# A change to a kernel

A Trainium2 kernel in raw Bass. Each change is traced through the code before it is run; then its result is given, and at the end why.

## The inputs

From the reference program:

~~~python
kernel_name = 'mk_gnn_resnorm_d2_gnn_r8_7e2000'
~~~

The reference program's inputs, by name, type and shape:

~~~text
x: float32 [12500, 256]
src: int32 [200000]
dst: int32 [200000]
edge_attr_4: float32 [200000, 4]
edge_attr_8: float32 [200000, 8]
L0_gnn_W: float32 [256, 256]
L0_gnn_att_src: float32 [4, 64]
L0_gnn_att_dst: float32 [4, 64]
L0_gnn_bias: float32 [256]
L0_gnn_skip_W: float32 [256, 256]
L1_gnn_w1_s: float32 [64, 64]
L1_gnn_w1_v: float32 [64, 64]
L1_gnn_wsc_s: float32 [64, 64]
L1_gnn_wsc_v: float32 [64, 64]
L1_gnn_w2_s: float32 [128, 64]
L1_gnn_w2_v: float32 [128, 64]
L1_gnn_fc_w1: float32 [8, 64]
L1_gnn_fc_w2: float32 [64, 64]
L1_gnn_fc_w3: float32 [64, 256]
L1_gnn_g_s: float32 [64]
L1_gnn_g_v: float32 [64]
~~~

## The kernel

This version passes the check below. Parts that the changes do not touch are left out, as marked.

~~~python
from contextlib import ExitStack
import numpy as np
import concourse.bass as bass
from concourse import mybir
F32 = mybir.dt.float32
BF16 = mybir.dt.bfloat16
I32 = mybir.dt.int32
U16 = mybir.dt.uint16
ALU = mybir.AluOpType
ACT = mybir.ActivationFunctionType
AX = mybir.AxisListType
RMAX = bass.bass_isa.ReduceOp.max
ds = bass.ds
P = 128
NO_NODE = 1 << 20
GROUP = 4
PAIR = 2
CHUNK = 7
TURN = 4
TURN_D = 8
def sizes(n_nodes, n_edges):
    nb = -(-n_nodes // (P * 2 * CHUNK)) * 2 * CHUNK
    ew = -(-n_edges // P)
    t = -(-(ew + nb - 1) // P) * P
    return nb, nb * P, ew, t
def wait(eng, s, value):
    if not (isinstance(value, int) and value <= 0):
        eng.wait_ge(s, value)
def wait_apart(eng, s, value):
    if not (isinstance(value, int) and value <= 0):
        eng.wait_ge(s, value)
        eng.nop(nofuse=True)
def landed(g, slot, dmas=1):
    return dmas * (16 // TURN * g + 16 - 16 // TURN * slot)
def steps(eng, n, lead, tail, step, turn=TURN):
    first, last = 2 * turn, (n - lead) // turn * turn
    for g in range(-lead, first):
        step(g, g % turn, lambda v: 0 <= v < n)
    with eng.Fori(first // turn, last // turn) as i:
        for slot in range(turn):
            step(i * turn + slot, slot, lambda v: True)
    for g in range(last, n + tail):
        step(g, g % turn, lambda v: 0 <= v < n)
# ... lines 44 to 56 left out
def kernel_body(nc, x, xT, edges_sd, window_ends, ea8, ea4, W, WT, att_src, att_dst, bias, skip_W,
                                w1_s, w1_v, wsc_s, wsc_v, w2_s, w2_v, fc_w1, fc_w2, fc_w3, g_s, g_v, out,
                                n_nodes, n_edges):
    NB, NP, EW, T = sizes(n_nodes, n_edges)
    D = x.shape[1]
    H, C = att_src.shape
    MUL = w1_s.shape[0]
    NBAS = fc_w1.shape[0]
    HW = D + H
    WR = D + 4
    OR = D + 1
    NG, NU, NC = T // GROUP, T // PAIR, T // P
    NQ = -(-NC // 4)
    SLOPE, EPS = 0.2, 1e-5
# ... lines 71 to 73 left out
    def dram(name, shape, dt):
        return nc.dram_tensor(name, shape, dt).ap()
    h_tab = dram("h_tab", [NP, HW], F32)
    w_tab = dram("w_tab", [T * P, WR], F32)
    ot_tab = dram("ot_tab", [NG, P, GROUP * P], BF16)
    src_tab = dram("src_tab", [T, P], U16)
    x1_tab = dram("x1_tab", [NP, D], F32)
    ZERO = -(-(NP + P) // (NG * 32))
    part = [dram(f"part{k}", [NG * 32 * ZERO, OR], F32) for k in range(GROUP)]
    with ExitStack() as ctx:
        def sb(name, shape, dt=F32):
            return ctx.enter_context(nc.sbuf_tensor(name, shape, dt))
        def sem(name):
            return ctx.enter_context(nc.semaphore(name))
        def sems(prefix, names):
            return [sem(f"{prefix}_{n}") for n in names.split()]
        PS = ctx.enter_context(nc.psum_tensor("PS", [P, 8, 512], F32))
# ... lines 91 to 109 left out
        BIG = NB * 3 * D // 2
        big = sb("big", [P, BIG])
        ACC = BIG - NB * HW
        TABLES = 2 * EW + 2 * T + 4 * NC * P
        assert ACC * NB >= 0 and TABLES <= NB * HW and (3 * D // 2 - HW) * NB <= ACC
        acc = big[:, ACC:].rearrange("p (b d) -> p b d", d=HW)
        y3 = big[:, :].bitcast(BF16).rearrange("p (b i d) -> p b i d", i=3, d=D)
        tables = big[:, ACC:]
        ARENA = 10152
# ... lines 119 to 121 left out
        def cut_of(name, where, limit, n, at=None):
            at = used.get(name, 0) if at is None else at
            used[name] = at + n
            assert used[name] <= limit, (name, used[name], limit)
            return where[:, at:at + n]
        def cut(n, new_stage=False):
            return cut_of("arena", arena, ARENA, n, 0 if new_stage else None)
        def cut_b(n, new_stage=False):
            return cut_of("arena", arena, ARENA, n, B_KEPT if new_stage else None)
        def cut_a(n, new_stage=False):
            return cut_of("big", big, ACC, n, 0 if new_stage else None)
# ... lines 133 to 135 left out
        at = 2 * EW + 2 * T
        sd_in = tables[:, at:at + 2 * NC * P].bitcast(I32).rearrange("p (c w e) -> p c w e", c=NC, w=2)
        sd_f = tables[:, at + 2 * NC * P:at + 4 * NC * P].rearrange("p (c w e) -> p c w e", c=NC, w=2)
        src_u = tables[:, at:at + NC * P // 2].bitcast(U16).rearrange("p (c e) -> p c e", c=NC)
        x_in = cut_a(4 * CHUNK * P, True).rearrange("p (s k n) -> p s k n", s=2, k=2)
        h_out = cut_a(2 * CHUNK * HW).rearrange("p (s k d) -> p s k d", s=2, k=CHUNK)
        bounds = cut_a(2)
        cnt = cut_a(8)
        two = cut_a(33)
        b128 = cut_a(NC)
        tile_col = cut_a(NC)
        wcol = cut_a(NC).bitcast(I32)
        skw = cut(2 * D, True).rearrange("p (k n) -> p k n", k=2)
        brow = cut(D)
        wm = cut(2 * P).rearrange("p (k u) -> p k u", k=2)
        ones = cut(P)
        pself = cut(NB * H).rearrange("p (b h) -> p b h", h=H)
        rden = cut(NB * H).rearrange("p (b h) -> p b h", h=H)
        B_KEPT = used["arena"]
        iota_n = cut(P)
        zeros = cut(ZERO * OR)[0:32, :]
        fc1 = cut(P)[0:2 * NBAS, :]
        fc2 = cut(P)
        fc3 = cut(D)
        ac3 = cut(NB * 3 * H).bitcast(BF16).rearrange("p (b i h) -> p b i h", i=3, h=2 * H)
        dloc = cut(T // 2).bitcast(BF16)
        eat = cut(TURN * 2 * P).rearrange("p (s e) -> p s e", s=TURN)
        t1, t2, h1, h2 = (cut(2 * 2 * P).rearrange("p (s e) -> p s e", s=2) for _ in range(4))
        sh = cut(TURN * GROUP * 4).rearrange("p (s k d) -> p s k d", s=TURN, k=GROUP)
        own_h = cut(D)
        upper = cut_a(P)
        Wx = cut_a(2 * (D + 2 * H)).rearrange("p (k n) -> p k n", k=2)
        WTs = cut_a(2 * D).rearrange("p (k n) -> p k n", k=2)
        att = cut_a(4 * H).rearrange("p (k n) -> p k n", k=2)
        logits = cut_a(NB * 3 * H).rearrange("p (b h) -> p b h", h=3 * H)
        lt = cut_a(NB * 2 * H).rearrange("p (b h) -> p b h", h=2 * H)
        m_buf = cut_a(HW + (H + 1) * P)
        m_row = m_buf[:, 0:HW]
        m_val = m_buf[:, HW:HW + H * P].rearrange("p (h e) -> p h e", h=H)
        m_out = m_buf[:, HW + H * P:HW + (H + 1) * P]
        m_idx = cut_a(1).bitcast(I32)
        m_dst = cut_a(1)
        m_red = cut_a(H)
        hg = cut_a(TURN * GROUP * HW, True).rearrange("p (s k d) -> p s k d", s=TURN, k=GROUP)
        oh = cut_a(TURN * GROUP * P).rearrange("p (s k n) -> p s k n", s=TURN, k=GROUP)
        ots = cut_a(TURN * GROUP * P // 2).bitcast(BF16).rearrange("p (s k e) -> p s k e", s=TURN, k=GROUP)
        wst = cut_a(TURN * GROUP * WR).rearrange("p (s k d) -> p s k d", s=TURN, k=GROUP)
        otp = PS[:, 0, 0:GROUP * P // 2].bitcast(BF16).rearrange("p (k e) -> p k e", k=GROUP)
        sidx = cut_a(TURN * GROUP).bitcast(I32).rearrange("p (s k) -> p s k", s=TURN)
        za = cut_a(2 * GROUP * H).rearrange("p (s k h) -> p s k h", s=2, k=GROUP)
        ad = cut_a(4 * GROUP * H).rearrange("p (s k h) -> p s k h", s=2, k=GROUP)
        zb = cut_a(2 * GROUP * H).rearrange("p (s k h) -> p s k h", s=2, k=GROUP)
        b_x = cut_b(TURN * D, True).rearrange("p (s d) -> p s d", s=TURN)
        b_xT = cut_b(TURN * 2 * P).rearrange("p (s k n) -> p s k n", s=TURN, k=2)
        b_v = cut_b(TURN * D).rearrange("p (s d) -> p s d", s=TURN)
        b_e = cut_b(TURN * D).rearrange("p (s d) -> p s d", s=TURN)
        b_x1 = cut_b(TURN * D).rearrange("p (s d) -> p s d", s=TURN)
        b_x1T = cut_b(TURN * 2 * P).rearrange("p (s k n) -> p s k n", s=TURN, k=2)
        b_r = cut_b(TURN * D).rearrange("p (s d) -> p s d", s=TURN)
        SKIP_BANK, B_T_BANK, Y_MAP_BANK = (0, 1), 2, (3, 4)
        stat = sb("stat", [P, TURN, 6])
        mv = sb("mv", [P, TURN, 4])
        wt = cut(TURN * PAIR * WR, True).rearrange("p (s k d) -> p s k d", s=TURN, k=PAIR)
        c_ot = cut(2 * GROUP * P // 2).bitcast(BF16).rearrange("p (s k e) -> p s k e", s=2, k=GROUP)
        mid = cut(2 * PAIR * 6 * MUL).rearrange("p (s k c u) -> p s k c u", s=2, k=PAIR, c=6)
        midT = cut(PAIR * 3 * P).rearrange("p (k c e) -> p k c e", k=PAIR, c=3)
        o_sb = cut(2 * PAIR * D).rearrange("p (s k d) -> p s k d", s=2, k=PAIR)
        same = cut(TURN * PAIR * P).rearrange("p (s k e) -> p s k e", s=TURN, k=PAIR)
        o_cmb = cut(TURN * PAIR * OR).rearrange("p (s k d) -> p s k d", s=TURN, k=PAIR)
        evs = cut(PAIR * 3 * MUL).rearrange("p (k d u) -> p k d u", k=PAIR, d=3)
        c_src = cut(GROUP * P // 2).bitcast(U16)
        turned = cut(PAIR * 3 * MUL).rearrange("p (k d u) -> p k d u", k=PAIR, d=3)
        evt = cut(PAIR * MUL).rearrange("p (k u) -> p k u", k=PAIR)
        c_d = sb("c_d", [P, TURN, PAIR])
        c_idx = sb("c_idx", [P, TURN, PAIR], I32)
        c_sh = sb("c_sh", [P, TURN, PAIR, 3])
        Y_BANK, T_BANK, V_BANK, SUM_BANK, S_BANK, COUNT_BANK = (0, 1), (2, 3), 4, 5, 6, 7
        o_s = PS[:, S_BANK, 0:PAIR * MUL].rearrange("p (k u) -> p k u", k=PAIR)
        o_v = PS[:, V_BANK, :].rearrange("p (k j u) -> p k j u", k=PAIR, j=4)
        summed = PS[:, SUM_BANK, :].rearrange("p (k d) -> p k d", k=PAIR)
        counts = PS[:, COUNT_BANK, 0:PAIR * 2].rearrange("p (k c) -> p k c", k=PAIR)
        c_num = sb("c_num", [P, TURN, PAIR, 2])
        d_p = cut_a(TURN * GROUP * OR, True).rearrange("p (s k d) -> p s k d", s=TURN, k=GROUP)
        d_x = cut(TURN_D * D, True).rearrange("p (s d) -> p s d", s=TURN_D)
        d_xT = cut(2 * 2 * P).rearrange("p (s k n) -> p s k n", s=2, k=2)
        d_sc = cut(2 * D).rearrange("p (s d) -> p s d", s=2)
        d_o = cut(TURN * D).rearrange("p (s d) -> p s d", s=TURN)
        d_q = cut(2 * D).rearrange("p (s d) -> p s d", s=2)
        d_z = cut(TURN_D * D).rearrange("p (s d) -> p s d", s=TURN_D)
        d_out = cut(TURN * D).rearrange("p (s d) -> p s d", s=TURN)
        d_sq = sb("d_sq", [P, TURN, 2])
        d_pk = sb("d_pk", [P, TURN, 4])
        d_pw = sb("d_pw", [P, TURN, 4])
        d_nm = sb("d_nm", [P, TURN, 1])
        DEG, MS, VAR = slice(0, 1), slice(1, 3), slice(3, 4)
        TAB_BANK, D_T_BANK, SC_BANK = (0, 1, 2, 3), 4, (5, 6)
        (s_iota, s_zeroed, s_const, s_watt_in, s_w, s_scaled, s_ends, s_tab, s_tabp, s_win, s_watt, s_hwatt) = sems(
# ... lines 233 to 237 left out
        s_hps, s_hev, s_sdin, s_sdf, s_sdst, s_sdp, s_sdT, s_amax, s_gmax, s_lg, s_self, s_acc0, s_dl = sems(
            "s", "hps hev sdin sdf sdst sdp sdT amax gmax lg self acc0 dl")
        (s_idx, s_oh, s_otp, s_ots, s_ad, s_z, s_p, s_msg, s_agg, s_acc, s_f1, s_t1, s_h1, s_f2, s_t2, s_h2, s_f3,
         s_wev) = sems("a", "idx oh otp ots ad z p msg agg acc f1 t1 h1 f2 t2 h2 f3 wev")
        slots = "0 1 2 3"
        s_ownin, s_ownp, s_own = sems("a_own", "in p sum")
        s_hg, s_otst, s_ea, s_sh, s_wst = (sems(f"a_{n}", slots) for n in ("hg", "otst", "ea", "sh", "wst"))
        (s_rden, s_bsum, s_bskip, s_bv, s_bm, s_be, s_belu, s_bs, s_bmv, s_brstd, s_bx1, s_bxp, s_bxT, s_by,
         s_bout, s_br, s_bmid, s_blo) = sems(
            "b", "rden sum skip v m e elu s mv rstd x1 xp xT y out r mid lo")
        s_bin, s_bst = sems("b_in", slots), sems("b_st", slots)
        (s_cy, s_csh, s_csame, s_cix, s_cpr, s_cmid, s_ccnt, s_cnum, s_cmt, s_cmT, s_co, s_cos, s_cov, s_cturn, s_csum, s_ccmb) = sems(
            "c", "y sh same ix pr mid cnt num mt mT o os ov turn sum cmb")
        s_cw, s_add = sems("c_w", slots), sems("c_add", slots)
        s_cin, s_cpa = sems("c_in", "0 1"), sems("c_pa", "0 1")
        (s_dadd, s_dsum, s_dxp, s_dxT, s_dmap, s_dsc, s_dpk, s_dpw, s_do, s_dsq, s_dn, s_dz, s_dmv, s_dnm, s_dout) = sems(
            "d", "add sum xp xT map sc pk pw o sq n z mv nm out")
        s_din, s_dst = sems("d_in", slots), sems("d_st", slots)
        block = ctx.enter_context(nc.Block())
        TAB_WINDOWS, TAB_STEPS = 5, 8
        SD_PARTS = 2
        LG_PARTS, LG_SELF = 10, 13
        HUGE, RANGE = 1e30, 60.0
        IN_RANGE = "both rows are clamped to their range where they are built"
        N_W_ATT = 2 + 2 * H
        N_W = 2 + 8 + 5 + 2 * 6 + 4
        NCH = NB // CHUNK
        xv = xT.rearrange("(k p) n -> p k n", p=P)
        x1b = x1_tab.rearrange("(b p) d -> b p d", p=P)
        def one(v, i):
            return v[ds(i, 1)].rearrange("o p d -> (o p) d")
        def when_wide(eng):
            eng.wait_ge(s_flag, 1)
            return eng.If(eng.value_load(wide[:, :], min_val=0, max_val=1) > 0)
        def numbers(eng, row, at, n, below):
            return nc.values_load_multi_w_load_instructions(row[:, ds(at, n)], engines=(eng.engine,), min_val=0,
                                                            max_val=below - 1,
                                                            skip_runtime_bounds_check_because=IN_RANGE)[1]
        @block.sync
        def _(sp):
            loads = [0]
            def load(to, what, done=s_w):
                sp.dma_start(to, what).then_inc(done, 16)
                loads[0] += 1
            sp.dma_start(ends.bitcast(I32), window_ends.rearrange("(o s) w -> o s w", o=1).to_broadcast([NB, 2, EW])
                         ).then_inc(s_ends, 16)
            load(WTs[:, :, :], WT.rearrange("(k p) n -> p k n", p=P), s_watt_in)
# ... lines 285 to 290 left out
            def load_x(c, s, before):
                wait(sp, s_hps, before)
                sp.dma_start(x_in[:, s, :, :], xv[:, :, ds(c * (CHUNK * P), CHUNK * P)]).then_inc(s_xin[s], 16)
# ... lines 294 to 306 left out
            for i in range(2):
                load(fc1[i * NBAS:(i + 1) * NBAS, i * MUL:(i + 1) * MUL], fc_w1)
                load(fc2[i * MUL:(i + 1) * MUL, i * MUL:(i + 1) * MUL], fc_w2)
                for to, of in ((0, 0), (1, 2), (2, 1), (3, 3)):
                    load(fc3[i * MUL:(i + 1) * MUL, to * MUL:(to + 1) * MUL], fc_w3[:, of * MUL:(of + 1) * MUL])
            load(gfull[:, 0:MUL], g_s.rearrange("(o n) -> o n", o=1).to_broadcast([P, MUL]))
            for d in range(1, 4):
                load(gfull[:, MUL * d:MUL * (d + 1)], g_v.rearrange("(o n) -> o n", o=1).to_broadcast([P, MUL]))
            assert loads[0] == N_W_ATT + N_W
            with sp.Fori(1, NCH // 2) as i:
# ... lines 317 to 355 left out
            def step_b(b, s, there):
                n = (s + 3) % TURN
                if there(b + 3):
                    wait(sp, s_belu, b)
                    wait(sp, s_bskip, b)
                    sp.dma_start(b_x[:, n, :], one(xb, b + 3)).then_inc(s_bin[n], 16)
                    sp.dma_start(b_xT[:, n, :, :], xv[:, :, ds((b + 3) * P, P)]).then_inc(s_bin[n], 16)
                m = (s - 2) % TURN
                if there(b - 2):
                    wait(sp, s_bx1, 2 * (b - 1))
                    sp.dma_start(one(x1b, b - 2), b_x1[:, m, :]).then_inc(s_bst[m], 16)
# ... lines 367 to 371 left out
            def step_c(u, s, there):
# ... lines 373 to 383 left out
                if s % 2 == 0 and there(u):
                    wait(sp, s_csame, u)
                    sp.dma_start(c_src[:, :],
                                 src_tab[ds(u * PAIR, GROUP), :].rearrange("(o k) e -> o (k e)", o=1
                                                                          ).to_broadcast([P, GROUP * P])
                                 ).then_inc(s_cpa[s // 2], 16)
            steps(sp, NU, 4, 0, step_c)
# ... lines 391 to 393 left out
            def step_d(b, slot, there):
                s = slot % TURN
                n = (slot + 4) % TURN_D
                if there(b + 4):
                    wait(sp, s_dsum, b + 1)
                    for k in range(GROUP):
                        sp.dma_start(d_p[:, s, k, :], one(pb[k], b + 4)).then_inc(s_din[s], 16)
                    wait(sp, s_dz, b - 3)
                    sp.dma_start(d_x[:, n, :], one(x1b, b + 4)).then_inc(s_din[s], 16)
# ... lines 403 to 406 left out
        def _(pool):
# ... lines 408 to 417 left out
            for c in range(NC):
                pool.indirect_dma_start(sd_in[:, c, :, :].rearrange("p w e -> p (w e)"), None, edges_sd,
                                        bass.IndirectOffsetOnAxis(ap=wcol[:, c:c + 1], axis=0)
                                        ).then_inc(s_sdin, 16)
            if NB * HW > TABLES:
                g.memset(tables[:, TABLES:], 0.0).then_inc(s_acc0, 1)
            hv = h_tab.rearrange("(c k p) d -> c p k d", k=CHUNK, p=P)
            def store_h(c, s):
                wait_apart(pool, s_hev, 2 * CHUNK * (c + 1))
                pool.dma_start(hv[ds(c, 1)].rearrange("o p k d -> (o p) k d"), h_out[:, s, :, :]
                               ).then_inc(s_hst[s], 16)
# ... lines 429 to 446 left out
            def step_a(g, s, there):
                if there(g):
                    wait_apart(pool, s_idx, g + 1)
                    for k in range(GROUP):
                        wait_apart(pool, s_agg, GROUP * (g - TURN) + k + 1)
                        pool.indirect_dma_start(hg[:, s, k, :], None, h_tab,
                                                bass.IndirectOffsetOnAxis(ap=sidx[:, s, k:k + 1], axis=0)
                                                ).then_inc(s_hg[s], 16)
            steps(pool, NG, 0, 0, step_a)
            def step_b(b, s, there):
                if there(b - 4):
                    wait(pool, s_bmid, b - 3)
                    g.tensor_tensor(y3[:, ds(b - 4, 1), 2, :].rearrange("p o d -> p (o d)"), b_r[:, s, :],
                                    y3[:, ds(b - 4, 1), 1, :].rearrange("p o d -> p (o d)"), ALU.subtract).then_inc(s_blo, 1)
                if there(b):
                    wait(pool, s_bmv, 3 * (b + 1))
                    g.tensor_tensor(mv[:, s, 3:4], mv[:, s, 2:3], half[:, 0:1], ALU.pow).then_inc(s_brstd, 1)
# ... lines 464 to 466 left out
            def step_c(u, s, there):
                if there(u):
                    wait_apart(pool, s_cix, 2 * (u + 1))
                    for k in range(PAIR):
                        q = s % 2 * PAIR + k
                        wait_apart(pool, s_ccmb, u + 1)
                        wait_apart(pool, s_add[q], 8 * u - 8 * (s % 2))
                        pool.indirect_dma_start(part[q], bass.IndirectOffsetOnAxis(ap=c_idx[:, s, k:k + 1], axis=0),
                                                o_cmb[:, s, k, :], None, compute_op=ALU.add).then_inc(s_add[q], 16)
            steps(pool, NU, 0, 0, step_c)
            ob = out.rearrange("(b p) d -> b p d", p=P)
            def step_d(b, slot, there):
                s = slot % TURN
                n, o = (s + 3) % TURN, (s - 7) % TURN
                if there(b + 3):
                    wait(pool, s_din[n], landed(b + 3, n, 1 + GROUP))
                    g.tensor_tensor(d_p[:, n, 0, :], d_p[:, n, 0, :], d_p[:, n, 1, :], ALU.add).then_inc(s_dadd, 1)
                if there(b - 7):
                    wait_apart(pool, s_dout, b - 6)
                    pool.dma_start(one(ob, b - 7), d_out[:, o, :]).then_inc(s_dst[o], 16)
                if there(b - 5) or there(b + 2):
                    wait(pool, s_dpk, b + 3)
                    g.tensor_tensor(d_pw[:, s, :], d_pk[:, s, :], half[:, :], ALU.pow).then_inc(s_dpw, 1)
            steps(pool, NB, 3, 7, step_d, TURN_D)
        @block.scalar
        def _(act):
            a = nc.scalar
            act.wait_ge(s_watt, 1)
            a.copy(Wx[:, :, D:], PS[:, 6, 0:4 * H].rearrange("p (k j) -> p k j", k=2)).then_inc(s_hwatt, 1)
            def evacuate_h(c, s, stored):
                wait_apart(act, s_hst[s], stored)
                for k in range(CHUNK):
                    wait_apart(act, s_hps, CHUNK * c + k + 1)
                    a.copy(h_out[:, s, k, :], PS[:, k, 0:HW]).then_inc(s_hev, 1)
                    a.copy(logits[:, ds(c * CHUNK + k, 1), 0:2 * H].rearrange("p o j -> p (o j)"),
                           PS[:, k, D:D + 2 * H]).then_inc(s_hev, 1)
            for c in range(2):
                evacuate_h(c, c, 0)
            with act.Fori(1, NCH // 2) as i:
                for s in range(2):
                    evacuate_h(i * 2 + s, s, i * 16)
            for q in range(NQ):
                n = min(4, NC - 4 * q) * P
                act.wait_ge(s_sdp, q + 1)
                a.copy(srcF[:, q * 4 * P:q * 4 * P + n], PS[:, q % 2, 0:n]).then_inc(s_sdT, 1)
            with when_wide(act):
                act.wait_ge(s_sdT, NQ)
                with act.Fori(0, T) as t:
                    wait_apart(act, s_mdone, t + 1)
                    a.copy(m_idx[:, :], srcF[:, ds(t, 1)])
                    a.copy(m_dst[:, :], dloc[:, ds(t, 1)]).then_inc(s_mcol, 1)
            act.wait_ge(s_lg, LG_SELF)
            a.activation(pself[:, :, :], lt[:, :, 0:H], ACT.Exp).then_inc(s_self, 1)
            act.wait_ge(s_sdT, NQ)
            def sources(g, s):
                a.copy(sidx[:, s, :], srcF[:, ds(g * GROUP, GROUP)]).then_inc(s_idx, 1)
            act.wait_ge(s_self, 1)
            def step_a(g, s, there, own):
                n, m, o = (s + 1) % TURN, (s - 1) % TURN, (s - 3) % TURN
                def radial_weights(i):
                    wait(act, s_f3, 2 * (g - 3) + i + 1)
                    for k in (2 * i, 2 * i + 1):
                        a.mul(wst[:, o, k, 0:2 * MUL], PS[:, 4 + i, k % 2 * D:k % 2 * D + 2 * MUL],
                              sh[:, o, k, 0:1]).then_inc(s_wev, 1)
                    a.copy(wst[:, o, 2 * i:2 * i + 2, 2 * MUL:D],
                           PS[:, 4 + i, :].rearrange("p (k d) -> p k d", k=2)[:, :, 2 * MUL:D]).then_inc(s_wev, 1)
                if there(g - 3):
                    wait(act, s_wst[o], landed(g - 7, o) if there(g - 7) else 0)
                    wait(act, s_sh[o], landed(g - 3, o))
                    a.copy(wst[:, o, :, D:WR], sh[:, o, :, :])
                    radial_weights(0)
                if there(g - 1):
                    wait(act, s_z, 5 * g)
                    a.activation(hg[:, m, :, D:HW], za[:, m % 2, :, :], ACT.Exp).then_inc(s_p, 1)
                if there(g - 3):
                    radial_weights(1)
                if there(g + 3):
                    sources(g + 3, (s + 3) % TURN)
                if there(g - 1):
                    wait(act, s_f2, g)
                    wait(act, s_h2, g - 2)
                    a.activation(t2[:, m % 2, :], PS[:, 7, 0:2 * P], ACT.Tanh, scale=0.5).then_inc(s_t2, 1)
                if there(g + 1):
                    wait(act, s_f1, g + 2)
                    wait(act, s_h1, g)
                    a.activation(t1[:, n % 2, :], PS[:, 6, 0:2 * P], ACT.Tanh, scale=0.5).then_inc(s_t1, 1)
                if there(g + 1):
                    wait(act, s_otp, g + 2)
                    wait(act, s_otst[n], landed(g - 3, n) if there(g - 3) else 0)
                    wait(act, s_ad, g - 2)
                    a.copy(ots[:, n, :, :], otp).then_inc(s_ots, 1)
                if s == 1 and own is not None:
                    wait(act, s_ownin, own * 16 + 16)
                    for h in range(H):
                        last = a.mul(own_h[:, h * C:(h + 1) * C], own_h[:, h * C:(h + 1) * C],
                                     pself[:, ds(own, 1), h:h + 1].rearrange("p o h -> p (o h)"))
                    last.then_inc(s_ownp, 1)
            steps_with_blocks(act, NG, NB, 3, 3, step_a)
            def step_b(b, s, there):
                m, n = (s - 1) % TURN, (s + 1) % TURN
                def y_part(block, i):
                    return y3[:, ds(block, 1), i, :].rearrange("p o d -> p (o d)")
                if there(b - 3):
                    wait(act, s_by, b - 2)
                    a.copy(y_part(b - 3, 0), PS[:, Y_MAP_BANK[n % 2], 0:D]).then_inc(s_bout, 1)
                if there(b - 4):
                    wait(act, s_br, b - 3)
                    a.copy(y_part(b - 4, 1), b_r[:, s, :]).then_inc(s_bmid, 1)
                if there(b + 1):
                    wait(act, s_bv, b + 2)
                    wait(act, s_bs, b - 2)
                    a.activation(b_e[:, n, :], b_v[:, n, :], ACT.Relu, scale=-1.0).then_inc(s_bm, 1)
                if there(b + 1):
                    wait(act, s_bm, b + 2)
                    a.activation(b_e[:, n, :], b_e[:, n, :], ACT.Exp, scale=-1.0).then_inc(s_be, 1)
                if there(b - 1):
                    wait(act, s_bxp, b)
                    wait(act, s_by, b - 4)
                    a.copy(b_x1T[:, m, :, :], PS[:, B_T_BANK, 0:256].rearrange("p (k n) -> p k n", k=2)
                           ).then_inc(s_bxT, 1)
            steps(act, NB, 1, 4, step_b)
            act.wait_ge(s_blo, NB)
# ... lines 589 to 592 left out
                def transposed(k):
                    wait(act, s_co, u - 1)
                    wait(act, s_cmt, PAIR * (u - 1) + k + 1)
                    a.copy(midT[:, k, :, :], PS[:, T_BANK[k], 0:3 * P].rearrange("p (c e) -> p c e", c=3)
                           ).then_inc(s_cmT, 1)
# ... lines 598 to 648 left out
        def _(pe):
# ... lines 650 to 669 left out
            def node_maps(c, s, arrived):
                pe.wait_ge(s_xin[s], arrived)
                for k in range(CHUNK):
                    wait(pe, s_hev, 2 * (CHUNK * (c - 1) + k + 1))
                    for j in range(2):
                        last = mm(PS[:, k, 0:D + 2 * H], x_in[:, s, j, k * P:(k + 1) * P], Wx[:, j, :],
                                  start=(j == 0), stop=(j == 1))
                    last.then_inc(s_hps, 1)
# ... lines 678 to 695 left out
            with when_wide(pe):
                with pe.Fori(0, T) as t:
                    pe.wait_ge(s_mcol, t + 1)
                    nc.tensor.transpose(PS[:, 1, 0:P], m_dst[:, 0:1].to_broadcast([P, P]), ident[:, :])
                    pe.wait_ge(s_mrow, t * 16 + 16)
                    for h in range(H):
                        last = nc.tensor.transpose(PS[:, 0, h * P:(h + 1) * P],
                                                   m_row[:, D + h:D + h + 1].to_broadcast([P, P]), ident[:, :])
                    last.then_inc(s_mps, 1)
            pe.wait_ge(s_scaled, 1)
            pe.wait_ge(s_lg, LG_PARTS)
            def step_a(g, s, there):
                n, m, p, o = (s + 1) % TURN, (s - 1) % TURN, (s - 2) % TURN, (s - 3) % TURN
                def third_layer():
                    wait(pe, s_h2, g - 2)
                    wait(pe, s_wev, 6 * (g - 3))
                    for k in range(2):
                        for i in range(2):
                            last = mm(PS[:, 4 + i, k * D:(k + 1) * D],
                                      h2[i * MUL:(i + 1) * MUL, o % 2, k * P:(k + 1) * P],
                                      fc3[i * MUL:(i + 1) * MUL, :], start=True, stop=True)
                            if k == 1:
                                last.then_inc(s_f3, 1)
                def sums(k):
                    t = GROUP * (g - 2) + k
                    wait(pe, s_msg, t + 1)
                    wait(pe, s_acc, t - 1)
                    mm(PS[:, 2 + k % 2, 0:HW], oh[:, p, k, :], hg[:, p, k, :], start=True, stop=True).then_inc(s_agg, 1)
                if there(g - 2):
                    sums(0)
# ... lines 726 to 782 left out
                def transpose_mid(k):
                    wait(pe, s_cmid, u)
                    wait(pe, s_cmT, PAIR * (u - 2) + k + 1)
                    for j in range(3):
                        last = nc.tensor.transpose(PS[:, T_BANK[k], j * P:(j + 1) * P],
                                                   mid[:, m % 2, k, 2 * j:2 * j + 2, :].rearrange("p c u -> p (c u)"),
                                                   ident[:, :])
                    last.then_inc(s_cmt, 1)
                def sum_equal():
                    wait(pe, s_cos, u - 2)
                    wait(pe, s_cov, u - 2)
                    wait(pe, s_csame, u - 2)
                    wait(pe, s_ccmb, u - 3)
                    for k in range(PAIR):
                        last = mm(summed[:, k, :], same[:, o, k, :], o_sb[:, o % 2, k, :], start=True, stop=True)
                    last.then_inc(s_csum, 1)
                def count():
                    wait(pe, s_cnum, u - 3)
                    for k in range(PAIR):
                        eq = same[:, o, k, :].bitcast(BF16)[:, 1::2]
                        mm(counts[:, k, 0:1], eq, valid[:, ds((u - 3) * PAIR + k, 1)], start=True, stop=True)
                        last = mm(counts[:, k, 1:2], eq, rank_b[:, :], start=True, stop=True)
                    last.then_inc(s_ccnt, 1)
                def second_map():
                    wait(pe, s_cos, u - 1)
                    wait(pe, s_cov, u - 1)
                    for k in range(PAIR):
                        wait(pe, s_cmT, PAIR * (u - 1) + k + 1)
                        mm(o_s[:, k, :], midT[:, k, 0, :], w2m[:, 0:MUL], start=True, stop=True)
                        for j in range(2):
                            last = mm(o_v[:, k, 2 * j:2 * j + 2, :].rearrange("p j u -> p (j u)"), midT[:, k, 1 + j, :],
                                      w2m[:, (1 + 2 * j) * MUL:(3 + 2 * j) * MUL], start=True, stop=True)
                    last.then_inc(s_co, 1)
# ... lines 816 to 862 left out
        def _(dve):
# ... lines 864 to 880 left out
            def link(ins):
                tab[0] += 1
                ins.then_inc(s_tab, 1)
                dve.wait_ge(s_tab, tab[0])
            dve.wait_ge(s_ends, 16)
            link(v.tensor_copy(ends, ends.bitcast(I32)))
            for col, which, bound in ((0, 1, 0), (1, 0, 1), (2, 1, 1)):
                link(v.tensor_scalar(stepm[:, 0:EW], ends[:, which, :], bounds[0:NB, bound:bound + 1], None,
                                     ALU.is_lt, ALU.add, accum_out=cnt[0:NB, col:col + 1]))
            link(v.tensor_scalar(cnt[0:NB, 3:4], cnt[0:NB, 1:2], cnt[0:NB, 0:1], 0.0, ALU.subtract, ALU.max))
            dve.wait_ge(s_tabp, 1)
            link(v.tensor_tensor(cnt[0:NB, 4:5], PS[0:NB, 7, 64:65], cnt[0:NB, 3:4], ALU.add))
            link(v.tensor_tensor(cnt[0:NB, 5:6], cnt[0:NB, 2:3], cnt[0:NB, 0:1], ALU.subtract))
            v.memset(two[:, 0:1], 1.0)
# ... lines 895 to 898 left out
            v.tensor_scalar(block_row, flat[0:1, :], float(NB - 1), 0.0, ALU.min, ALU.max)
            link(v.tensor_tensor(iota_t[32:33, :], flat[32:33, :], iota_t[32:33, :], ALU.add))
            v.tensor_scalar(window_row, iota_t[32:33, :], float(EW - 1), 0.0, ALU.min, ALU.max)
            cols = PS[:, 7, 128:128 + 2 * NC].rearrange("p (c j) -> p c j", j=2)
            v.tensor_scalar(b128[:, :], cols[:, :, 0], float(P), None, ALU.mult)
            link(v.tensor_tensor(tile_col[:, :], cols[:, :, 1], tile_col[:, :], ALU.add))
            v.tensor_scalar(wcol[:, :], tile_col[:, :], float(EW - 1), None, ALU.min).then_inc(s_win, 1)
            dve.wait_ge(s_win, 1)
# ... lines 907 to 916 left out
            v.tensor_tensor(sd_f[:, :, 1, :], sd_in[:, :, 1, :],
                            b128[:, :].rearrange("p (c o) -> p c o", o=1).to_broadcast([P, NC, P]),
                            ALU.subtract).then_inc(s_sdf, 1)
            dve.wait_ge(s_sdf, 1)
# ... lines 921 to 925 left out
            def link_lg(ins):
                lg[0] += 1
                ins.then_inc(s_lg, 1)
                dve.wait_ge(s_lg, lg[0])
            def leaky(to, z):
                return v.scalar_tensor_tensor(to, z, SLOPE, z, ALU.mult, ALU.max)
            a_src = logits[:, :, 0:H]
            top = logits[:, :, 2 * H:]
            v.tensor_reduce(amax[:, 0:H], a_src.rearrange("p b h -> p h b"), AX.X, ALU.max)
            link_lg(v.tensor_scalar(lt[:, :, 0:H], a_src, -1.0, None, ALU.mult))
            v.tensor_reduce(amax[:, H:], lt[:, :, 0:H].rearrange("p b h -> p h b"), AX.X, ALU.max).then_inc(s_amax, 1)
            dve.wait_ge(s_gmax, 1)
            link_lg(v.tensor_copy(top, gmax[:, 0:H].rearrange("p (o h) -> p o h", o=1).to_broadcast([P, NB, H])))
            link_lg(v.tensor_tensor(m_red[0:1, :], gmax[0:1, 0:H], gmax[0:1, H:], ALU.add))
            link_lg(v.tensor_reduce(spread[:, 0:1], m_red[0:1, :], AX.X, ALU.max))
            v.tensor_scalar(wide[:, :], spread[:, 0:1], RANGE, None, ALU.is_gt).then_inc(s_flag, 1)
            for q in range(NQ):
                n = min(4, NC - 4 * q) * P
                dve.wait_ge(s_sdp, q + 1)
                v.tensor_scalar(dloc[:, q * 4 * P:q * 4 * P + n], PS[:, 2 + q % 2, 0:n], -1.0, float(P), ALU.max,
                                ALU.min).then_inc(s_dl, 1)
            with when_wide(dve):
                dve.wait_ge(s_dl, NQ)
                v.tensor_copy(top, a_src).then_inc(s_mdone, 1)
                with dve.Fori(0, T) as t:
                    b = dve.value_load(block_row[:, ds(t, 1)], min_val=0, max_val=NB - 1)
                    dve.wait_ge(s_mps, t + 1)
                    v.tensor_scalar(m_out, PS[:, 1, 0:P], part_no[:, 0:1], -HUGE, ALU.not_equal, ALU.mult).then_inc(s_mc, 1)
                    dve.wait_ge(s_mc, t * 3 + 1)
                    v.tensor_tensor(m_val, PS[:, 0, :].rearrange("p (h e) -> p h e", h=H),
                                    m_out.rearrange("p (o e) -> p o e", o=1).to_broadcast([P, H, P]), ALU.add
                                    ).then_inc(s_mc, 1)
                    dve.wait_ge(s_mc, t * 3 + 2)
                    v.tensor_reduce(m_red[:, :], m_val, AX.X, ALU.max).then_inc(s_mc, 1)
                    dve.wait_ge(s_mc, t * 3 + 3)
                    dve.wait_ge(s_mdone, t + 1)
                    x = logits[:, ds(b, 1), 2 * H:].rearrange("p o h -> p (o h)")
                    v.tensor_tensor(x, x, m_red[:, :], ALU.max).then_inc(s_mdone, 1)
                dve.wait_ge(s_mdone, T + 1)
            link_lg(v.tensor_tensor(lt[:, :, H:], logits[:, :, H:2 * H], top, ALU.add))
            link_lg(leaky(top, lt[:, :, H:]))
            link_lg(v.tensor_copy(ac3[:, :, 0, :], logits[:, :, H:]))
            link_lg(v.tensor_tensor(lt[:, :, :], logits[:, :, H:], ac3[:, :, 0, :], ALU.subtract))
            link_lg(v.tensor_copy(ac3[:, :, 1, :], lt[:, :, :]))
            link_lg(v.tensor_tensor(ac3[:, :, 2, :], lt[:, :, :], ac3[:, :, 1, :], ALU.subtract))
            assert lg[0] == LG_PARTS
            link_lg(v.tensor_tensor(lt[:, :, 0:H], a_src, logits[:, :, H:2 * H], ALU.add))
            link_lg(leaky(lt[:, :, 0:H], lt[:, :, 0:H]))
            link_lg(v.tensor_tensor(lt[:, :, 0:H], lt[:, :, 0:H], top, ALU.subtract))
            assert lg[0] == LG_SELF
            dve.wait_ge(s_dl, NQ)
            v.tensor_scalar(valid[:, :], dloc[:, :], 0.0, None, ALU.is_ge).then_inc(s_dl, 1)
            dve.wait_ge(s_dl, NQ + 1)
            v.scalar_tensor_tensor(valid[:, :], dloc[:, :], float(P), valid[:, :], ALU.is_lt, ALU.mult).then_inc(s_dl, 1)
            for s in range(2):
                dve.wait_ge(s_hst[s], 16 * (NCH // 2))
            dve.wait_ge(s_acc0, 4 if NB * HW > TABLES else 3)
            def step_a(g, s, there, own):
                n, m, o = (s + 2) % TURN, (s - 1) % TURN, (s - 2) % TURN
                def half_silu(to, t, z):
                    return v.scalar_tensor_tensor(to, t, 1.0, z, ALU.add, ALU.mult)
                def message(k):
                    x = hg[:, o, k, 0:D].rearrange("p (h c) -> p h c", h=H)
                    v.tensor_tensor(x, x, hg[:, o, k, D:HW].rearrange("p (h o) -> p h o", o=1).to_broadcast([P, H, C]),
                                    ALU.mult).then_inc(s_msg, 1)
                def add_up(k):
                    t = GROUP * (g - 2) + k
                    wait(dve, s_agg, t + 1)
                    wait(dve, s_acc, t)
                    x = acc[:, ds(b[k], 1), :].rearrange("p o d -> p (o d)")
                    v.tensor_tensor(x, x, PS[:, 2 + k % 2, 0:HW], ALU.add).then_inc(s_acc, 1)
                if there(g - 2):
                    wait(dve, s_p, g - 1)
                    message(0)
                    message(1)
                    message(2)
                    b = numbers(dve, block_row, (g - 2) * GROUP, GROUP, NB)
                if s == 3 and own is not None:
                    wait_apart(dve, s_ownp, own + 1)
                    wait(dve, s_acc, GROUP * (g - 2))
                    x = acc[:, ds(own, 1), 0:D].rearrange("p o d -> p (o d)")
                    v.tensor_tensor(x, x, own_h[:, :], ALU.add).then_inc(s_own, 1)
                if there(g - 1):
                    wait(dve, s_ad, g)
                    v.tensor_reduce(ad[:, m % 2, :, :],
                                    PS[:, 1, 0:GROUP * 6 * H].rearrange("p (k i j) -> p k j i", k=GROUP, i=3),
                                    AX.X, ALU.add).then_inc(s_z, 1)
                if there(g):
                    wait(dve, s_t1, g + 1)
                    wait(dve, s_f2, g - 1)
                    half_silu(h1[:, s % 2, :], t1[:, s % 2, :], PS[:, 6, 0:2 * P]).then_inc(s_h1, 1)
                if there(g - 1):
                    wait(dve, s_hg[m], landed(g - 1, m, GROUP))
                    wait(dve, s_z, 5 * g - 4)
                    v.tensor_tensor(za[:, m % 2, :, :], hg[:, m, :, D:HW], ad[:, m % 2, :, 0:H], ALU.add).then_inc(s_z, 1)
                if s == 3 and own is not None:
                    wait(dve, s_own, own + 1)
                if there(g - 2):
                    add_up(0)
                if there(g - 1):
                    wait(dve, s_z, 5 * g - 3)
                    leaky(zb[:, m % 2, :, :], za[:, m % 2, :, :]).then_inc(s_z, 1)
                if there(g - 2):
                    message(3)
                if there(g - 1):
                    wait(dve, s_z, 5 * g - 2)
                    v.tensor_tensor(za[:, m % 2, :, :], zb[:, m % 2, :, :], ad[:, m % 2, :, H:], ALU.subtract
                                    ).then_inc(s_z, 1)
                if there(g - 2):
                    add_up(1)
                    wait(dve, s_t2, g - 1)
                    wait(dve, s_f3, 2 * (g - 3))
                    half_silu(h2[:, o % 2, :], t2[:, o % 2, :], PS[:, 7, 0:2 * P]).then_inc(s_h2, 1)
                    add_up(2)
                if there(g - 1):
                    wait(dve, s_z, 5 * g - 1)
                    v.tensor_scalar(za[:, m % 2, :, :], za[:, m % 2, :, :], 0.0, None, ALU.min).then_inc(s_z, 1)
                if there(g - 2):
                    add_up(3)
                if there(g + 2):
                    wait(dve, s_agg, GROUP * (g - 1))
                    v.tensor_tensor(oh[:, n, :, :],
                                    iota_n[:, :].rearrange("p (o n) -> p o n", o=1).to_broadcast([P, GROUP, P]),
                                    dloc[:, ds((g + 2) * GROUP, GROUP)].rearrange("p (k o) -> p k o", o=1
                                                                                  ).to_broadcast([P, GROUP, P]),
                                    ALU.is_equal).then_inc(s_oh, 1)
            steps_with_blocks(dve, NG, NB, 2, 2, step_a)
            dve.wait_ge(s_acc, T)
            dve.wait_ge(s_self, 1)
            v.tensor_tensor(rden[:, :, :], acc[:, :, D:HW], pself[:, :, :], ALU.add).then_inc(s_rden, 1)
            dve.wait_ge(s_rden, 1)
            v.reciprocal(rden[:, :, :], rden[:, :, :]).then_inc(s_rden, 1)
            dve.wait_ge(s_rden, 2)
            def mean_and_variance(s, b, done):
                wait_apart(dve, done, 3 * b + 1)
                v.bn_aggr(mv[:, s, 0:2], stat[:, s, :]).then_inc(done, 1)
            def variance_plus_eps(s, b, done):
                wait(dve, done, 3 * b + 2)
                v.tensor_scalar(mv[:, s, 2:3], mv[:, s, 1:2], EPS, None, ALU.add).then_inc(done, 1)
            def normalized(to, of, s):
                return v.tensor_scalar(to, of, mv[:, s, 0:1], mv[:, s, 3:4], ALU.subtract, ALU.mult)
            def step_b(b, s, there):
                n, m = (s + 1) % TURN, (s - 1) % TURN
                if there(b + 1):
                    v.tensor_tensor(b_v[:, n, :].rearrange("p (h c) -> p h c", h=H),
                                    acc[:, ds(b + 1, 1), 0:D].rearrange("p o (h c) -> p (o h) c", h=H),
                                    rden[:, ds(b + 1, 1), :].rearrange("p o (h c) -> p (o h) c", c=1
                                                                       ).to_broadcast([P, H, C]),
                                    ALU.mult).then_inc(s_bsum, 1)
                if there(b):
                    wait(dve, s_be, b + 1)
                    wait(dve, s_bin[s], landed(b, s, 2))
                    v.scalar_tensor_tensor(b_e[:, s, :], b_e[:, s, :], -1.0, b_x[:, s, :], ALU.add, ALU.add
                                           ).then_inc(s_belu, 1)
                if there(b + 1):
                    wait(dve, s_bsum, b + 2)
                    wait(dve, s_bskip, b + 2)
                    v.tensor_tensor(b_v[:, n, :], b_v[:, n, :], PS[:, SKIP_BANK[n % 2], 0:D], ALU.add).then_inc(s_bv, 1)
                if there(b):
                    wait(dve, s_belu, b + 1)
                    v.scalar_tensor_tensor(b_v[:, s, :], b_v[:, s, :], 0.0, b_e[:, s, :], ALU.max, ALU.add
                                           ).then_inc(s_bs, 1)
                if there(b - 1):
                    wait(dve, s_brstd, b)
                    wait(dve, s_bst[m], landed(b - 5, m) if there(b - 5) else 0)
                    normalized(b_x1[:, m, 0:MUL], b_v[:, m, 0:MUL], m).then_inc(s_bx1, 1)
                if there(b):
                    wait(dve, s_bs, b + 1)
                    v.bn_stats(stat[:, s, :], b_v[:, s, :]).then_inc(s_bmv, 1)
                if there(b - 1):
                    normalized(b_x1[:, m, MUL:D].rearrange("p (d u) -> p d u", d=3),
                               b_v[:, m, MUL:D].rearrange("p (u d) -> p d u", d=3), m).then_inc(s_bx1, 1)
                if there(b):
                    mean_and_variance(s, b, s_bmv)
                if there(b - 3):
                    wait(dve, s_bout, b - 2)
                    wait(dve, s_blo, b - 6)
                    v.tensor_tensor(b_r[:, n, :], PS[:, Y_MAP_BANK[n % 2], 0:D],
                                    y3[:, ds(b - 3, 1), 0, :].rearrange("p o d -> p (o d)"), ALU.subtract
                                    ).then_inc(s_br, 1)
                if there(b):
                    variance_plus_eps(s, b, s_bmv)
            steps(dve, NB, 1, 3, step_b)
            def step_c(u, s, there):
                m = s
                if there(u):
                    y = PS[:, Y_BANK[s % 2], :].rearrange("p (k d u) -> p k d u", k=PAIR, d=4)
                    w = wt[:, s, :, 0:D].rearrange("p k (a b u) -> p k a b u", a=2, b=2)
                    sh1 = wt[:, s, :, D + 1:D + 4].rearrange("p k (d o) -> p k d o", o=1).to_broadcast([P, PAIR, 3, MUL])
                    wait(dve, s_cy, u + 1)
                    wait(dve, s_cw[s], landed(u, s, PAIR))
                    wait(dve, s_cmt, PAIR * (u - 1))
                    def spread(z):
                        return z.rearrange("p k (o u) -> p k o u", o=1).to_broadcast([P, PAIR, 3, MUL])
                    v.tensor_tensor(evs[:, :, :, :], y[:, :, 1:4, :], sh1, ALU.mult).then_inc(s_cpr, 1)
                    v.tensor_tensor(mid[:, s % 2, :, 0:3:2, :], w[:, :, :, 0, :],
                                    y[:, :, 0:1, :].to_broadcast([P, PAIR, 2, MUL]), ALU.mult).then_inc(s_cpr, 1)
                    v.tensor_tensor(mid[:, s % 2, :, 3:6, :], y[:, :, 1:4, :], spread(w[:, :, 0, 1, :]), ALU.mult)
                if there(u - 4):
                    wait(dve, s_cnum, u - 3)
                    v.tensor_scalar(c_d[:, m, :], c_num[:, m, :, 1], rank_top[:, 0:1], trash[:, 0:1], ALU.is_ge, ALU.mult
                                    ).then_inc(s_cix, 1)
                if there(u):
                    wait(dve, s_cpr, 4 * u + 1)
                    v.tensor_tensor(evt[:, :, :], evs[:, :, 0, :], evs[:, :, 1, :], ALU.add).then_inc(s_cpr, 1)
                if there(u - 2):
                    wait(dve, s_co, u - 1)
                    wait(dve, s_csh, u - 1)
                    wait(dve, s_csum, u - 3)
                    v.tensor_tensor(turned[:, :, :, :], o_v[:, :, 0:1, :].to_broadcast([P, PAIR, 3, MUL]),
                                    c_sh[:, (s - 2) % TURN, :, :].rearrange("p k (d o) -> p k d o", o=1
                                                                            ).to_broadcast([P, PAIR, 3, MUL]),
                                    ALU.mult).then_inc(s_cturn, 1)
                if there(u):
                    wait(dve, s_cpr, 4 * u + 3)
                    v.tensor_tensor(evt[:, :, :], evt[:, :, :], evs[:, :, 2, :], ALU.add).then_inc(s_cpr, 1)
                if there(u - 2):
                    wait(dve, s_cturn, u - 1)
                    v.tensor_tensor(o_sb[:, s % 2, :, MUL:D].rearrange("p k (d u) -> p k d u", d=3), turned[:, :, :, :],
                                    o_v[:, :, 1:4, :], ALU.add).then_inc(s_cov, 1)
                if there(u - 4):
                    wait(dve, s_cix, 2 * u - 7)
                    for k in range(PAIR):
                        wait(dve, s_add[m % 2 * PAIR + k], 8 * (u - 8) + 16 - 8 * (m % 2) if there(u - 8) else 0)
                    v.tensor_tensor(c_idx[:, m, :], c_d[:, m, :], srcF[:, ds((u - 4) * PAIR, PAIR)], ALU.max
                                    ).then_inc(s_cix, 1)
                if there(u):
                    wait(dve, s_cpr, 4 * u + 4)
                    v.tensor_tensor(mid[:, s % 2, :, 1, :], evt[:, :, :], w[:, :, 1, 1, :], ALU.mult
                                    ).then_inc(s_cmid, 1)
                p = (s - 2) % TURN
                if p % 2 == 0 and there(u - 2):
                    wait(dve, s_cpa[p // 2], landed(u - 2, p))
                    wait(dve, s_csum, u - 4)
                    wait(dve, s_ccnt, u - 4)
                    for k in range(GROUP):
                        last = v.tensor_scalar(same[:, p + k // PAIR, k % PAIR, :], c_src[:, k * P:(k + 1) * P],
                                               srcF[:, ds((u - 2) * PAIR + k, 1)], None, ALU.is_equal)
                    last.then_inc(s_csame, 2)
            steps(dve, NU, 0, 4, step_c)
            def step_d(b, slot, there):
                s = slot % TURN
                n2, n1, m1, m2, m3 = ((s + i) % TURN for i in (2, 1, -1, -2, -3))
                z2 = (slot - 2) % TURN_D
                wait(dve, s_dpw, b - 1)
                if there(b + 2):
                    wait(dve, s_dsum, b + 3)
                    v.tensor_scalar(d_pk[:, s, DEG], PS[:, TAB_BANK[n2], D:D + 1], 1.0, float(2 * MUL), ALU.max,
                                    ALU.mult)
                if there(b - 1):
                    wait(dve, s_dsq, b)
                    v.tensor_scalar(d_pk[:, s, MS], d_sq[:, m1, :], EPS, None, ALU.add)
                if there(b - 4):
                    wait(dve, s_dmv, 2 * (b - 4) + 2)
                    v.tensor_scalar(d_pk[:, s, VAR], mv[:, s, 1:2], EPS, None, ALU.add).then_inc(s_dpk, 1)
                else:
                    v.memset(d_pk[:, s, VAR], 1.0).then_inc(s_dpk, 1)
                if there(b - 2):
                    wait(dve, s_dpw, b + 2)
                    wait(dve, s_dout, b - 8)
                    v.scalar_tensor_tensor(d_z[:, z2, 0:MUL], d_o[:, m2, 0:MUL], d_pw[:, m1, 1:2], gfull[:, 0:MUL],
                                           ALU.mult, ALU.mult).then_inc(s_dn, 1)
                    v.scalar_tensor_tensor(d_z[:, z2, MUL:D], d_o[:, m2, MUL:D], d_pw[:, m1, 2:3], gfull[:, MUL:D],
                                           ALU.mult, ALU.mult).then_inc(s_dn, 1)
                if there(b + 1):
                    wait(dve, s_dpw, b + 2)
                    wait(dve, s_dsc, b + 2)
                    wait(dve, s_dsq, b - 2)
                    v.scalar_tensor_tensor(d_o[:, n1, :], PS[:, TAB_BANK[n1], 0:D], d_pw[:, m1, DEG],
                                           d_sc[:, (s + 1) % 2, :], ALU.mult, ALU.add).then_inc(s_do, 1)
                if there(b - 2):
                    wait(dve, s_dn, 2 * (b - 1))
                    v.tensor_tensor(d_z[:, z2, :], d_z[:, z2, :], d_x[:, z2, :], ALU.add).then_inc(s_dz, 1)
                if there(b - 5):
                    wait(dve, s_dpw, b + 2)
                    wait(dve, s_dout, b - 8)
# ... lines 1202 to 1210 left out
_WEIGHTS = ["bias", "skip_W", "w1_s", "w1_v", "wsc_s", "wsc_v", "w2_s", "w2_v", "fc_w1", "fc_w2", "fc_w3", "g_s", "g_v"]
def kernel(**inputs):
# ... lines 1213 to 1243 left out
    aps = {k: nc.dram_tensor(f"in_{k}", v.shape, mybir.dt.from_np(v.dtype), kind="ExternalInput").ap()
           for k, v in arrays.items()}
    out = nc.dram_tensor("out", [np_, x.shape[1]], F32, kind="ExternalOutput").ap()
# ... lines 1247 to 1250 left out
~~~

## The check

Each version is built for the chip and then run in the instruction-level simulator with its race detector on. The run must end, and the outputs must be finite and agree with the reference within bounds. A version can fail by a data race, a semaphore race, a deadlock, NaN or inf, wrong values, a read of memory that it has not written, or a refusal by the build. The simulator fills memory that was never written with NaN and refuses most reads of bytes that still belong to an earlier tile. The race detector takes semaphore waits and drains, with what follows from them, as order. Queue order serves between TensorE's matmuls and transposes, except in the row-tile case below; on another engine it does not order a compute instruction's write after an earlier compute instruction's read, whatever the distance. It also counts as data races, when nothing orders them, two engines on one PSUM bank and 32-partition quadrant, reads included; two matmuls from different row tiles of one tiling mode into one bank and quadrant; and two Pool instructions in which different Q7 cores both read or both write the same 16 partitions, the cores being counted from each operand's start partition. A wait on an engine's compute instruction covers its earlier compute instructions. Most reads of SBUF or PSUM bytes last written under another tensor's name are refused, padding included.

## Change 1, to the kernel above

~~~diff
--- before.py
+++ after.py
@@ -181,6 +181,7 @@
         ots = cut_a(TURN * GROUP * P // 2).bitcast(BF16).rearrange("p (s k e) -> p s k e", s=TURN, k=GROUP)
         wst = cut_a(TURN * GROUP * WR).rearrange("p (s k d) -> p s k d", s=TURN, k=GROUP)
         otp = PS[:, 0, 0:GROUP * P // 2].bitcast(BF16).rearrange("p (k e) -> p k e", k=GROUP)
+        p_ps = PS[:, 0, 3 * P:3 * P + 2 * GROUP * H].rearrange("p (s k h) -> p s k h", s=2, k=GROUP)
         sidx = cut_a(TURN * GROUP).bitcast(I32).rearrange("p (s k) -> p s k", s=TURN)
         za = cut_a(2 * GROUP * H).rearrange("p (s k h) -> p s k h", s=2, k=GROUP)
         ad = cut_a(4 * GROUP * H).rearrange("p (s k h) -> p s k h", s=2, k=GROUP)
@@ -537,7 +538,9 @@
                     radial_weights(0)
                 if there(g - 1):
                     wait(act, s_z, 5 * g)
-                    a.activation(hg[:, m, :, D:HW], za[:, m % 2, :, :], ACT.Exp).then_inc(s_p, 1)
+                    a.activation(hg[:, m, :, D:HW], za[:, m % 2, :, :], ACT.Exp)
+                    wait(act, s_msg, GROUP * (g - 2))
+                    a.activation(p_ps[:, m % 2, :, :], za[:, m % 2, :, :], ACT.Exp).then_inc(s_p, 1)
                 if there(g - 3):
                     radial_weights(1)
                 if there(g + 3):
@@ -986,7 +989,7 @@
                     return v.scalar_tensor_tensor(to, t, 1.0, z, ALU.add, ALU.mult)
                 def message(k):
                     x = hg[:, o, k, 0:D].rearrange("p (h c) -> p h c", h=H)
-                    v.tensor_tensor(x, x, hg[:, o, k, D:HW].rearrange("p (h o) -> p h o", o=1).to_broadcast([P, H, C]),
+                    v.tensor_tensor(x, x, p_ps[:, o % 2, k, :].rearrange("p (h o) -> p h o", o=1).to_broadcast([P, H, C]),
                                     ALU.mult).then_inc(s_msg, 1)
                 def add_up(k):
                     t = GROUP * (g - 2) + k
~~~

### Trace

1. The diff, hunk by hunk.
- Hunk 1 adds `p_ps`, a view of PSUM bank 0, fp32 columns 384 to 384 + 8H, shape [P, 2, GROUP, H]. Bank 0 also holds `otp`, columns 0 to 256.
- Hunk 2, ScalarE `step_a`: the Exp into `hg[:, m, :, D:HW]` loses its `s_p` increment. A wait `s_msg >= GROUP * (g - 2)` follows, then a second Exp from `za[:, m % 2]` into `p_ps[:, m % 2]`, which carries `s_p`.
- Hunk 3, VectorE `message(k)`: the second input becomes `p_ps[:, o % 2, k, :]` in place of `hg[:, o, k, D:HW]`.

2. Legality and bounds. `PS[:, 0, :].rearrange("p (h e) -> p h e", h=H)` is added into `m_val`, shaped [H, P], so H * 128 = 512 and H = 4. `p_ps` spans columns 384 to 416, inside the 512 of the bank and clear of `otp`'s bytes. ScalarE writes fp32 to PSUM, a 4-byte dtype. `message` has one PSUM tensor input and one SBUF input. The operands are legal.

3. Writer before reader. ScalarE at step g writes group g-1 into slot ((s-1) % 4) % 2 and brings `s_p` to g. VectorE at step g reads group g-2 from slot `o % 2` after `wait(dve, s_p, g - 1)`. At g = 2 it reads group 0, slot 0, needing `s_p >= 1`, which ScalarE step 1 gives on writing slot 0. At g = 7 it reads group 5, slot 1, with `s_p >= 6` from ScalarE step 6, m = 1. The last group NG-1 needs `s_p >= NG`, from step NG. The bytes are written under the name `PS` before each read.

4. The `hg` weights. TensorE's `sums` still reads `hg[:, p, k, :]` including D:HW. It waits on `s_msg`, which follows `s_p`; a wait on the second Exp covers the first. That order survives. The number of `s_p` increments is unchanged.

5. Slot reuse. ScalarE step g overwrites the slot of group g-3. Messages of group j bring `s_msg` to 4(j+1), so group g-3 is done at 4(g-2), the value waited on. Step 3 writes group 2 over group 0 and needs 4. The byte-level write after read is ordered.

6. Can the new wait deadlock? Messages of group g-3 run in VectorE step g-1, and `message(3)` precedes the `ALU.min` that brings `s_z` to 5g only if that min is in step g or later in g-1. VectorE step g handles `za` of group g-1 and ends at `s_z` = 5g. So `wait(act, s_z, 5 * g)` already implies VectorE step g-1 and all four messages of step g. The added wait is always met on arrival.

7. Does the Exp write collide with VectorE's bank 0 reads? By step 6, ScalarE's write at step g follows the min in VectorE step g, which covers `message(0..3)` of group g-2. VectorE's next messages wait on `s_p >= g`. This pair is ordered on both sides.

8. Other users of bank 0. The Trainium skill, page "PSUM — Partial Sum Buffer", states that two engines on one bank and quadrant collide even at disjoint columns and even read against read. ScalarE has, later in step g, `a.copy(ots[:, n, :, :], otp).then_inc(s_ots, 1)` for group g+1, a read of bank 0 over all 128 partitions. It comes after the Exp that raises `s_p` to g. VectorE step g+1 starts `message(0)` on `wait(dve, s_p, g)` alone. Is the copy ordered with these reads?
- Copy before message: VectorE's printed `step_a` never waits on `s_ots`. Its waits before `message(0)` in step g+1 are `s_p >= g` and those of step g. Those of step g could reach the copy only through an event after it; `s_t1 >= g + 1` comes from ScalarE step g-1, `s_t2 >= g - 1` from step g-1, and TensorE events `s_agg`, `s_ad >= g`, `s_f3` concern groups g-1 and earlier.
- Message before copy: the copy's waits are `s_otp >= g + 2`, `s_otst[n]`, `s_ad >= g - 2`, and before it `s_h2 >= g - 2`, `s_h1 >= g`, from VectorE steps g-1 and g-1. None printed reaches step g+1.
- First trip: ScalarE step 1 writes `p_ps` slot 0, then copies `otp` of group 2; VectorE step 2 reads `p_ps` slot 0. No printed wait lies between them.

9. TensorE's writes of `otp`, which increment `s_otp`, are in left-out lines, as is `steps_with_blocks`; they are not guessed at. An indirect order through `s_otp` would need TensorE to wait for messages of group g-1 before transposing group g+1; the printed `sums(0)` waits only for `s_msg` of group g-2 at its step g. Those writes are a second candidate against both the new Exp and the messages, since the Exp waits on no `s_otp` value.

10. Forecast. Data flow, counts and legality hold, and no deadlock arises. The fault is the sharing of bank 0: VectorE's reads of `p_ps` are unordered against ScalarE's read of `otp`, from VectorE step 2 on, and possibly against TensorE's writes there. The race detector is expected to report a PSUM bank conflict.

Verdict before the run: it fails with a data race (chance of passing: 3 in 100).

### Result

The version failed with a data race.

~~~text
PsumBankConflict: PSUM bank conflict (core 0): Activation WRITE(PS) and the earlier PE WRITE(PS) both use PSUM bank 0, partitions 0-31, and nothing orders them: the earlier instruction is PE instruction #268 and engine Activation is only synchronized with PE instructions through #258.
Prior Instruction I-5308 :  PE Matmult out=[dt.bfloat16@PS_set+384:[[8192, 128], [1, 128]]] in=[dt.bfloat16@ident_b_set:[[128, 128], [1, 128]], dt.bfloat16@big_set+11137:[[75264, 128], [2, 128]]] start_tensor_calc=True stop_tensor_calc=True is_transpose=True tile_size=(128, 128) tile_position=(0, 0)  update:S[a_otp]++1
Current Instruction I-3062 : ACT Activation out=[dt.float32@PS_set+384:[[4096, 128], [1, 16]]] in=[dt.float32@big_set+11408:[[37632, 128], [1, 16]], 0, 1, 0] func=ActivationFunctionType.Exp  update:S[a_p]++1
~~~

## Trying a fix

Steps 8 and 9 found this fault. I-3062 is the new Exp into `p_ps`; I-5308 is PE #268, an `otp` transpose, beyond the synchronized #258. `p_ps` needs a bank whose users are ordered: bank 2, provided all four messages precede `sums(0)`.

~~~diff
--- before.py
+++ after.py
@@ -182,5 +182,5 @@
         wst = cut_a(TURN * GROUP * WR).rearrange("p (s k d) -> p s k d", s=TURN, k=GROUP)
         otp = PS[:, 0, 0:GROUP * P // 2].bitcast(BF16).rearrange("p (k e) -> p k e", k=GROUP)
-        p_ps = PS[:, 0, 3 * P:3 * P + 2 * GROUP * H].rearrange("p (s k h) -> p s k h", s=2, k=GROUP)
+        p_ps = PS[:, 2, 3 * P:3 * P + 2 * GROUP * H].rearrange("p (s k h) -> p s k h", s=2, k=GROUP)
         sidx = cut_a(TURN * GROUP).bitcast(I32).rearrange("p (s k) -> p s k", s=TURN)
         za = cut_a(2 * GROUP * H).rearrange("p (s k h) -> p s k h", s=2, k=GROUP)
@@ -722,5 +722,5 @@
                 def sums(k):
                     t = GROUP * (g - 2) + k
-                    wait(pe, s_msg, t + 1)
+                    wait(pe, s_msg, GROUP * (g - 1))
                     wait(pe, s_acc, t - 1)
                     mm(PS[:, 2 + k % 2, 0:HW], oh[:, p, k, :], hg[:, p, k, :], start=True, stop=True).then_inc(s_agg, 1)
@@ -1003,4 +1003,5 @@
                     message(1)
                     message(2)
+                    message(3)
                     b = numbers(dve, block_row, (g - 2) * GROUP, GROUP, NB)
                 if s == 3 and own is not None:
@@ -1029,6 +1030,4 @@
                     wait(dve, s_z, 5 * g - 3)
                     leaky(zb[:, m % 2, :, :], za[:, m % 2, :, :]).then_inc(s_z, 1)
-                if there(g - 2):
-                    message(3)
                 if there(g - 1):
                     wait(dve, s_z, 5 * g - 2)
~~~

The Exp's `s_z >= 5 * g` follows `add_up(2)`, the last bank 2 read of group g-2. `sums(0)` of group g-1 then waits for all four messages, which follow `s_p`. Moving `message(3)` ahead of `add_up(0)` avoids a deadlock on `s_agg`, and the `s_msg` total is unchanged. Columns 384 to 416 lie past HW. The remaining risk is a left-out use of bank 2 during step_a, which is unlikely. Chance of passing: 88 in 100.

The patched version passed the check.

The run confirms that bank 2 with the wider wait passes; it was not run on a chip. The patch cures the fault: VectorE still takes the weights from PSUM. It gives up the overlap of `sums(0)` with messages 1 and 2. "Steps 8 and 9 found this fault" is half right: the reported pair is step 9's alone. The forecast's view of left-out bank 2 uses was a guess. No hunk was tested alone.

## Why change 1 failed

The deciding rule is the one the Trainium skill states on the page "PSUM — Partial Sum Buffer": two engines on one bank and quadrant must be ordered, even at disjoint columns.

In the passing kernel, ScalarE's only printed access to bank 0 in `step_a` is the `otp` copy, behind `wait(act, s_otp, g + 2)`. The new Exp stands before that wait.

On a chip an overlap raises `PSUM_COLLISION`, and the colliding ScalarE write is mostly dropped.

The trace in hindsight. The outcome came through a different pair on the right bank. Step 8 decided it with the bank rule, and step 10 ranked VectorE's `p_ps` reads against the `otp` copy first. The message reports step 9's "second candidate": the Exp against TensorE's transpose. That pair likely comes earlier, since the Exp of ScalarE step 1 precedes every `p_ps` read.

Step 9 rested on left-out TensorE lines; the result settles that no indirect order covers the Exp. It also confirms H = 4 from step 2, as 16 = GROUP * H. Step 8's pair is not in the message and also depends on left-out TensorE waits, so it remains unconfirmed. The patched version moves `p_ps` out of bank 0 and so removes both pairs at once, which leaves that question open.

To carry over. When a change puts a new buffer into free columns of a PSUM bank already in use, list every engine that touches the bank in the same 32-partition quadrants and order each new access against the accesses of every other engine there, beginning with the first new write against TensorE's writes. A wait that guards slot reuse of the new bytes does not by itself order the bank's other users.
